# Two layers of group-normalised directional convolution scans over an image batch

A Trainium2 kernel in Tile, and a series of changes to it. Each change is traced through the code, then its result is given.

The kernel runs twelve phases over groups of eight images: row phases scan 64 rows down and up, column phases scan 128 columns right and left, for two layers. In `step` the TensorE accumulates the tap products in PSUM, and the VectorE adds bias and input and writes the row or column back into one of three SBUF slots. Apart from those in `first_group`, statistics, scaling, permutes, loads, stores and spills are entries of `agenda`, and `catch_up(done)` traces the due ones before each scan step. `in_order` chains every instruction traced through it behind the previous one on its engine, while Tile derives data dependencies and gives slots to the single-buffered tags. For a phase in `JOINED`, the down scan shares `two_row_step` with the previous phase's up scan, and `place` puts its incoming rows where rows have left.

## The inputs

The reference program's inputs, by name, type and shape:

~~~text
x: float32 [32, 48, 64, 128]
L0_conv_down_w: float32 [48, 48, 5]
L0_conv_down_b: float32 [48]
L0_conv_right_w: float32 [48, 48, 5]
L0_conv_right_b: float32 [48]
L0_conv_left_w: float32 [48, 48, 5]
L0_conv_left_b: float32 [48]
L1_conv_down_w: float32 [48, 48, 5]
L1_conv_down_b: float32 [48]
L1_conv_right_w: float32 [48, 48, 5]
L1_conv_right_b: float32 [48]
L1_conv_left_w: float32 [48, 48, 5]
L1_conv_left_b: float32 [48]
~~~

## The kernel

This version passes the check below. Parts that the changes do not touch are left out, as marked.

~~~python
from contextlib import ExitStack
import concourse.bass as bass
import concourse.tile as tile
from concourse import mybir
from concourse._compat import with_exitstack
F32 = mybir.dt.float32
AF = mybir.ActivationFunctionType
ALU = mybir.AluOpType
C = 48
ODD = 64
P = ODD + C
TAPS = 5
GROUPS = 16
GN_EPS = 1e-5
SIDES = (slice(0, C), slice(ODD, ODD + C))
GB = 8
E8 = 8
FULL = 128
NG = E8 * C // FULL
NQ = 4
LOAD = 16
DOWN, RIGHT, LEFT = range(3)
PIECES = (
# ... lines 24 to 34 left out
PRODUCTS = (
# ... lines 36 to 45 left out
BORDER = 2 * C
COLUMNS = {(0, 2, 1): BORDER, (2, 0, -1): BORDER, (0, 1, 0): FULL - C // 3}
# ... lines 48 to 62 left out
                at, to, n = a, b, m
        runs.append((c0, c1, i, p0, at, to, n))
    return runs
WEIGHT_RUNS = weight_runs()
PHASES = (
    ("rows", 0, 0),
    ("rows", 0, 1),
    ("cols", 0, 0),
    ("rows", 0, 2),
    ("rows", 0, 3),
    ("cols", 0, 1),
    ("rows", 1, 0),
    ("rows", 1, 1),
    ("rows", 1, 2),
    ("rows", 1, 3),
    ("cols", 1, 0),
    ("cols", 1, 1),
)
JOINED = (8, 9)
@with_exitstack
def kernel_body(
    ctx: ExitStack,
    tc: tile.TileContext,
    x: bass.AP,
    w: bass.AP,
    bias: bass.AP,
    mask: bass.AP,
    out: bass.AP,
):
    nc = tc.nc
    B, _, H, W = x.shape
    NK = W // E8
    NH = H // E8
    KQ = NK // NQ
    WQ = W // NQ
    N = NK * GB
    RUN = KQ * GB
    LINE = E8 * RUN
    UNIT = NH * LINE
    SLOT = 2 * NG * UNIT
    HALF = H // 2
    NGRP = B // GB
    BN = 512
    CHANNEL = H * W * GB
    PAD = 1024
    WEIGHTS = NG * NG * FULL
    PR = C * H // FULL
    NBN = PR * W // BN
    assert N == FULL and SLOT == NG * HALF * N and SLOT == 6 * UNIT
    assert GB * PR * W == 2 * SLOT and PR % E8 == 0
    cpool = ctx.enter_context(tc.tile_pool(name="cpool", bufs=1))
    stat_pool = ctx.enter_context(tc.tile_pool(name="stat", bufs=1))
    dram = ctx.enter_context(tc.tile_pool(name="dram", bufs=1, space=bass.MemoryType.DRAM))
    ps_step = ctx.enter_context(
        tc.tile_pool(name="ps_step", bufs=1, space=bass.MemoryType.PSUM)
    )
    ps_rows = ctx.enter_context(
        tc.tile_pool(name="ps_rows", bufs=1, space=bass.MemoryType.PSUM)
    )
    ps_stat = ctx.enter_context(
        tc.tile_pool(name="ps_stat", bufs=1, space=bass.MemoryType.PSUM)
    )
    def const(shape, name):
        return cpool.tile(shape, F32, tag=name, name=name)
# ... lines 127 to 144 left out
    def kept(name):
        return [
            dram.tile([C, CHANNEL + PAD], F32, tag=f"{name}{g}", name=f"{name}{g}")[:, 0:CHANNEL]
            for g in range(NGRP)
        ]
    source = [
        [
            dram.tile([E8 * NQ, C, UNIT], F32, tag=f"xin{g}", name=f"xin{g}")
            if g
            else dram.tile([C, H, NQ, LINE], F32, tag=f"xin{g}", name=f"xin{g}")
            for g in range(NGRP)
        ],
        [
            dram.tile([NQ, NH, E8 * C, LINE], F32, tag=f"mid{g}", name=f"mid{g}")
# ... lines 159 to 162 left out
    taps = [
        [dram.tile([C, TAPS, C], F32, tag=f"taps{i}{j}", name=f"taps{i}{j}") for j in range(3)]
        for i in range(2)
    ]
    spill = [
        dram.tile([2 * NG, FULL, UNIT], F32, tag=f"spill{i}", name=f"spill{i}")
        for i in range(4)
    ]
    HELD = (2, 1, 0)
    held = {
        (j, half): dram.tile([NG, FULL, UNIT], F32, tag=f"held{j}{half}", name=f"held{j}{half}")
# ... lines 174 to 176 left out
    def by_row(t, e, h0, h1, q):
        t = t.rearrange("c (i q a e n) -> e a c i q n", i=E8, q=NQ, a=NH, e=E8)[e, h0 // E8]
        t = t[:, h0 % E8 : h0 % E8 + h1 - h0]
        return t.rearrange("c i q n -> c (i q) n") if q is None else t[:, :, q]
    def x_by_row(t, e, h0, h1):
        t = t.rearrange("(i q) c (a e n) -> e a c i q n", i=E8, a=NH, e=E8)[e, h0 // E8]
        return t[:, h0 % E8 : h0 % E8 + h1 - h0].rearrange("c i q n -> c (i q) n")
    def x_by_col(t, e, j):
        return t[e * NQ + j]
    def natural_row(t, e, h0, h1):
        return t.rearrange("c h q (e n) -> e c (h q) n", e=E8)[e, :, h0 * NQ : h1 * NQ]
    def natural_put(t, r):
        t = t.rearrange("c (a i) q n -> i (c a) (q n)", i=E8)[r % E8]
        return t.rearrange("(p r) n -> r p n", r=PR // E8)[r // E8]
    def natural_col(t, e, j):
        return t.rearrange("c (a i) q n -> i q c a n", i=E8)[e, j]
    def by_quarter(t, e, h0, h1, q):
        t = t[q].rearrange("a (i c) (e n) -> e c (a i) n", i=E8, e=E8)
        return t[e, :, h0:h1]
    def by_unit(t, o, j):
        at = [(o * FULL, 0, FULL)]
        if o == NG - 1:
            at = [(6 * C, 0, 2 * C), (5 * C + C // 3, 2 * C, FULL)]
        t = t[j].rearrange("a m n -> m a n")
        return [(t[r : r + p1 - p0], p0, p1) for r, p0, p1 in at]
    def by_line(t):
        return t.rearrange("p (a n) -> p a n", a=NH)
    def x_put(t, r):
        t = t.rearrange("(i q) c (a n) -> i (c a) q n", i=E8, a=NH)[r % E8]
        return t.rearrange("(p r) q n -> r p q n", r=PR // E8)[r // E8]
    def by_col(t, e, j):
        return t.rearrange("c (i q n) -> i q c n", i=E8, q=NQ)[e, j]
    def dma(dst, src, queue=None):
        (queue or nc.sync).dma_start(dst, src)
    tail = {}
    queues = (nc.sync.engine, nc.scalar.engine)
    together = []
    def in_order(fn, *args):
        traced = nc.cur_bb.bb.instructions
        n = len(traced)
        fn(*args)
        for ins in traced[n:]:
            if ins.engine in tail:
                tc.add_manual_dep(
                    ins,
                    tail[ins.engine].name,
                    mybir.DependencyInfo(
                        mybir.DependencyClass.NoSync, mybir.DependencyReason.DATA
                    ),
                    reason="in_order",
                )
            if ins.engine in queues and "DMA" in ins.opcode:
                if fn in together and "queue" in tail:
                    tc.add_manual_dep(
                        ins,
                        tail["queue"].name,
                        mybir.DependencyInfo(
                            mybir.DependencyClass.NoSync, mybir.DependencyReason.DATA
                        ),
                        reason="together",
                    )
                tail["queue"] = ins
            tail[ins.engine] = ins
    def pieces(o):
        return [(e, c0, c1, p0) for e, c0, c1, g, p0 in PIECES if g == o]
    coeffs = {}
    def slots(k):
        return (0, 1, 2) if k % 2 == 0 else (2, 1, 0)
    def load_weights(key: str, layer: int, way: int, dma=dma):
        t = taps[layer][way]
        for j in range(TAPS):
            d, si = divmod(TAPS - 1 - j, 2)
            dma(t[:, j], w[SIDES[si], layer, way, d, SIDES[0]])
        nc.gpsimd.memset(wt[key], 0.0)
        for c0, c1, i, p0, at, to, n in WEIGHT_RUNS:
            dma(
                wt[key][p0 : p0 + c1 - c0, i, to : to + n],
                t[c0:c1].rearrange("c k m -> c (k m)")[:, at : at + n],
            )
    def sided(t):
        return t.rearrange("(c s) n -> s c n", s=2)
# ... lines 258 to 269 left out
    def load_row_masks():
        for e, c0, c1, o, p0 in PIECES:
            dma(mask_in[p0 : p0 + c1 - c0, o], mask[c0:c1, SIDES[0]])
    def make_masks():
        blocks(mask_x.rearrange("p (g n) -> p g n", g=GROUPS), E8)
        each = mask_in[:, 0]
        blocks(each.rearrange("p (g n) -> p g n", g=GROUPS), C // GROUPS)
        for e, c0, c1, o, p0 in PIECES:
            nc.gpsimd.tensor_copy(maskp[:, o, p0 : p0 + c1 - c0], each[:, c0:c1])
    def spread_row_masks():
        by = C // GROUPS
        for n in range(E8):
            nc.gpsimd.tensor_scalar(
                mask_r.rearrange("p o (g n) -> p n o g", n=E8)[:, n],
                mask_in.rearrange("p o (g n) -> p n o g", n=by)[:, 0],
                2.0 / E8,
                None,
                ALU.mult,
            )
    def stat_tile(shape, name, key):
        return stat_pool.tile(shape, F32, tag=name, name=f"{name}_{key}")
    def scaling(key, layer, g, averages, masks, slack=0):
# ... lines 292 to 294 left out
        pool = nc.gpsimd
        def average(ps, *terms):
            for k, rhs in enumerate(terms):
                for i in range(n):
                    nc.tensor.matmul(
                        ps,
                        masks[i],
                        rhs[:, i],
                        start=k == 0 and i == 0,
                        stop=k == len(terms) - 1 and i == n - 1,
                    )
        def expand(ps, *terms):
            for o in range(NG):
                for k, rhs in enumerate(terms):
                    nc.tensor.matmul(
                        ps[:, o], maskp[:, o], rhs, start=k == 0, stop=k == len(terms) - 1
                    )
        def small(name):
            return stat_tile([FULL, NG, GB], name, key)
        ps = ps_stat.tile([FULL, 2 * NG + 2, GB], F32, tag="ps_stat", name=f"ps_{key}")
        average(ps[:, 0], mean_p)
        yield
        scale, offset = (
            stat_pool.tile(
# ... lines 319 to 399 left out
        def __init__(self, key, nv):
            self.nv = nv
            self.mv = stat_tile([FULL, 1, GB, 2], "mv_x", key)
            if nv:
                self.st = stat_tile([FULL, nv, NBN * 6], "bn", key)
            if nv < GB:
                self.sum, self.neg, self.dev2 = (
                    stat_tile([FULL, GB, NBN], f"{n}_x", key)[:, nv:] for n in ("sum", "neg", "dev2")
                )
        def take(self, i, nat, b):
            for n in range(nat.shape[-1] // BN):
                at = slice(6 * (i + n), 6 * (i + n + 1))
                nc.vector.bn_stats(self.st[:, b, at], nat[:, b, n * BN : (n + 1) * BN])
        def aggregate(self, b):
            nc.vector.bn_aggr(self.mv[:, 0, b], self.st[:, b])
# ... lines 415 to 466 left out
        def __init__(self, key):
            self.st = stat_tile([FULL, NG * GB, NQ * 6], "bn", key)
        def take(self, j, g, nat, b):
            view = nat.rearrange("p (n b) -> p b n", b=GB)
            nc.vector.bn_stats(self.st[:, g * GB + b, 6 * j : 6 * (j + 1)], view[:, b])
        def __call__(self, key, slack):
            mv = stat_tile([FULL, NG, GB, 2], "mv_r", key)
            for g in range(NG):
                for b in range(GB):
                    nc.vector.bn_aggr(mv[:, g, b], self.st[:, g * GB + b])
                yield
            self.result = mv[:, :, :, 0], mv[:, :, :, 1]
    class ResultStatsA:
        def __init__(self, key):
            self.sum, self.neg, self.dev2 = (
                stat_tile([FULL, NG * GB, NQ], n, key) for n in ("sum", "neg", "dev2")
            )
# ... lines 484 to 502 left out
        def __call__(self, key, slack):
# ... lines 504 to 523 left out
            self.result = tuple(t.rearrange("p (g b) -> p g b", g=NG) for t in (mean, var))
    x_masks = [mask_x]
    r_masks = [mask_r[:, g] for g in range(NG)]
    def flat(b):
        return x[b].rearrange("c h w -> (c h w)").rearrange("(p m) -> p m", p=FULL)
    def take_in(g, r0, nat):
        n = nat.shape[-1] // W
        src = x[g * GB : (g + 1) * GB].rearrange("b c h w -> b (c h w)")
        src = src.rearrange("b (p m) -> p b m", p=FULL)
        dma(nat, src[:, :, r0 * W : (r0 + n) * W])
    def permute(nat, r0, perm, engines):
        rows = perm.shape[-1] // (W * GB)
        src = nat.rearrange("p b (r q k e) -> p r q e k b", q=NQ, k=KQ, e=E8)
        dst = perm.rearrange("p (r q e k b) -> p r q e k b", r=rows, q=NQ, e=E8, b=GB)
        for i in range(rows * NQ):
            r, q = divmod(i, NQ)
            eng = engines[i * len(engines) // (rows * NQ)]
            copy = eng.copy if eng is nc.scalar else eng.tensor_copy
            copy(dst[:, r, q], src[:, r0 + r, q])
    def put_out(g, r, perm):
        n = perm.shape[-1] // (W * GB)
        for i in range(n):
            one = perm[:, i * W * GB : (i + 1) * W * GB]
            if g:
                dma(x_put(source[0][g], r + i), one.rearrange("p (q n) -> p q n", q=NQ))
            else:
                dma(natural_put(source[0][g], r + i), one)
    def row_views(k):
        return [slot[i].rearrange("p (o h n) -> p o h n", o=NG, h=HALF) for i in slots(k)]
    def place(k, h):
        first = k
        while first in JOINED:
            first -= 1
        since = k - first
        turned = (since + 1) // 2 % 2 if h < HALF else since % 2
        c = h % HALF // E8
        return HALF // E8 - 1 - c if turned else c
    def rows_at(k, h0, h1):
        places = sorted(place(k, h) for h in range(h0, h1, E8))
        at = places[0] * E8 + h0 % E8
        assert h0 // HALF == (h1 - 1) // HALF and places[-1] - places[0] == len(places) - 1
        return row_views(k)[h0 // HALF][:, :, at : at + h1 - h0]
    def row(k, h):
        return rows_at(k, h, h + 1)[:, :, 0]
    def move_rows(k, h0, h1, to_dram, q=None):
        _, layer, g = PHASES[k]
        t = (ups if to_dram else source)[layer][g]
        for h in range(h0, h1, E8):
            end = min(h1, h + E8)
            view = rows_at(k, h, end)
            for o in range(NG):
                for e, c0, c1, p0 in pieces(o):
                    here = view[p0 : p0 + c1 - c0, o]
                    if to_dram:
                        there = by_row(t, e, h, end, q)[c0:c1]
                    else:
                        there = (x_by_row if g else natural_row)(t, e, h, end)[c0:c1]
                    if q is None:
                        here = here.rearrange("p h (q n) -> p (h q) n", q=NQ)
# ... lines 583 to 588 left out
    def take_rows(k, h0, h1, o):
        _, layer, g = PHASES[k]
        turned = h1 - h0 > E8 and place(k, h0) > place(k, h0 + E8)
        if turned:
            for h in range(h0, h1, E8):
                take_rows(k, h, h + E8, o)
            return
        view = rows_at(k, h0, h1)
        for e, c0, c1, p0 in pieces(o):
            here = view[p0 : p0 + c1 - c0, o]
            for q in range(NQ):
                dma(
                    here[:, :, q * RUN : (q + 1) * RUN],
                    by_quarter(source[layer][g], e, h0, h1, q)[c0:c1],
                )
    def scale_rows(k, h0, h1, groups=range(NG)):
        _, layer, g = PHASES[k]
        scale, offset = coeffs[layer, g]
        view = rows_at(k, h0, h1).rearrange("p o h (k b) -> p o b h k", b=GB)
        for o in groups:
            for b in range(GB):
                args = view[:, o, b], scale[:, o, b : b + 1], offset[:, o, b : b + 1]
                nc.scalar.activation(
                    args[0], args[0], AF.Identity, bias=args[2], scale=args[1]
                )
    def scale_at_once(k, h0, h1, eng, o0=0, o1=NG):
        _, layer, g = PHASES[k]
        view = rows_at(k, h0, h1)[:, o0:o1]
        view = view.rearrange("p o h (k b) -> p o (h k) b", b=GB)
        for t, op in zip(coeffs[layer, g], (ALU.mult, ALU.add)):
            t = t[:, o0:o1].unsqueeze(2).to_broadcast([FULL, o1 - o0, (h1 - h0) * NK, GB])
            eng.tensor_tensor(view, view, t, op)
    UNITS = [(g, half) for g in range(NG) for half in range(2)]
    def quarter(k, j):
        return slot[slots(k)[j % 3]].rearrange("p (o s n) -> p s o n", s=2, o=NG)
    def load_unit(k, j, i, a0=0, a1=NH, e0=0, e1=E8, queue=None):
        _, layer, pair = PHASES[k]
        o, half = UNITS[i]
        part = slice(a0 * LINE, a1 * LINE)
        for e, c0, c1, p0 in pieces(o):
            if not e0 <= e < e1:
                continue
            dma(
                quarter(k, j)[p0 : p0 + c1 - c0, half, o, part],
                by_col(ups[layer][2 * pair + half], e, j)[c0:c1, part],
                queue,
            )
    turns = [0]
    def send_row(k, h, wanted):
        here = row(k - 1, h)
        for e, c0, c1, o, p0 in PIECES:
            if e not in wanted:
                continue
            for i, d0, d1, to, q0 in PIECES:
# ... lines 643 to 651 left out
    def send_rest(k, wanted):
        for e in wanted:
            for h in range(E8 - 1, -1, -1):
                send_row(k, h, (e,))
    together += [send_row, send_rest]
    def hold_queue(k):
        nc.scalar.copy(junk[:, BN - 1 :], quarter(k, 0)[:, 0, 0, RUN : RUN + 1])
    def spill_unit(k, i, back):
        _, layer, pair = PHASES[k]
        o, half = UNITS[i]
        here, there = quarter(k, 0)[:, half, o], spill[2 * layer + pair][i]
        if back:
            dma(here, there)
        else:
            dma(there, here)
# ... lines 667 to 680 left out
    def add_residual(k, j, i, nat, eng=nc.gpsimd):
        o, half = UNITS[i]
        unit = quarter(k, j)[:, half, o]
        eng.tensor_tensor(unit, unit, nat, ALU.add)
    def keep_result(k, j, i):
        _, layer, pair = PHASES[k]
        o, half = UNITS[i]
        for there, p0, p1 in by_unit(source[1][2 * pair + half], o, j):
            dma(there, by_line(quarter(k, j)[:, half, o])[p0:p1])
    def by_image(t):
        return t.rearrange("p (a e k b) -> p a b k e", a=NH, e=E8, b=GB)
    def by_w(t):
        return t.rearrange("p (a b k e) -> p a b k e", a=NH, b=GB, e=E8)
    def permute_unit(k, j, i, perm, engines):
        o, half = UNITS[i]
        src = by_image(quarter(k, j)[:, half, o])
        for a in range(NH):
            eng = engines[a % len(engines)]
            copy = eng.copy if eng is nc.scalar else eng.tensor_copy
            copy(by_w(perm)[:, a], src[:, a])
    def in_output(j, g, e):
        t = out[g * GB : (g + 1) * GB].rearrange("b c (a e) w -> e (c a) b w", e=E8)
        return t[e, :, :, j * WQ : (j + 1) * WQ]
    def store_result(k, j, i, perm):
        pair = PHASES[k][2]
        o, half = UNITS[i]
        for n, (e, c0, c1, p0) in enumerate(pieces(o)):
            dst = in_output(j, 2 * pair + half, e)[c0 * NH : c1 * NH]
            src = perm[p0 : p0 + c1 - c0].rearrange("p (a b n) -> p a b n", a=NH, b=GB)
            queue = nc.scalar if n % 2 and k == len(PHASES) - 1 else nc.sync
            dma(dst.rearrange("(c a) b n -> c a b n", a=NH), src, queue)
    def hold_result(j, i, perm):
        o, half = UNITS[i]
        dma(held[j, half][o], perm, nc.scalar)
    def let_result(j, half, e):
        src = held[j, half].rearrange("o p (a b n) -> (o p a) b n", a=NH, b=GB)
        for n, c0, c1, g, p0 in PIECES:
            if n == e:
                at = (g * FULL + p0) * NH
                dma(in_output(j, half, e)[c0 * NH : c1 * NH], src[at : at + (c1 - c0) * NH])
    def step(key, weights, b_at, src, inp, dst, whole, part):
        ps = [
            ps_step.tile([FULL, 2 * N], F32, tag=f"step{o}", name=f"step{o}_{key}")
            for o in range(NG)
        ]
        left = [sum(1 for p in PRODUCTS if p[1] == o) for o in range(NG)]
        seen = [0] * NG
        for i, o, s in PRODUCTS:
            seen[o] += 1
            m = COLUMNS.get((i, o, s), FULL)
            at = FULL * (o - NG * s - i + 1)
            nc.tensor.matmul(
                part(whole(ps[o])[0:m], -s),
                weights[:, i, at : at + m],
                part(src(i), s),
                start=seen[o] == 1,
                stop=seen[o] == left[o],
            )
            if seen[o] == left[o]:
                layer, way = b_at
                to, sums, term = dst(o), whole(ps[o]), inp(o)
                todo = [(to, sums, term)]
                if isinstance(term, tuple):
                    todo = [(to[:, c], sums[:, c], term[c]) for c in range(len(term))]
                for to, sums, term in todo:
                    nc.vector.scalar_tensor_tensor(
                        to, sums, bd[:, o, layer, way : way + 1], term, ALU.add, ALU.add
                    )
    def row_step(k, h, prev, inp, name):
        _, layer, g = PHASES[k]
        def part(t, s):
            return t[:, max(0, s) * GB : N + min(0, s) * GB]
        step(
            f"{layer}{g}{name}{h}",
            wt[f"down{layer}"],
            (layer, DOWN),
            lambda i: prev[:, i],
            lambda o: inp[:, o],
            lambda o: row(k, h)[:, o],
            lambda ps: ps[:, 0:N],
            part,
        )
    def beside(a, b):
        shift = b.offset - a.offset
        assert a.ap == b.ap and shift > 0
        return bass.AP(a.tensor, a.offset, [a.ap[0], (shift, 2), *a.ap[1:]])
    def two_row_step(ku, hu, kd, hd):
        _, layer, g = PHASES[ku]
        first = slots(ku)[0] < slots(kd)[0]
        def both(u, d, o):
            return beside(*((u[:, o], d[:, o]) if first else (d[:, o], u[:, o])))
        def inp(o):
            if hu:
                return both(row(ku, hu - 1), row(kd, hd), o)
            pair = last.rearrange("p (o n) -> p o n", o=NG)[:, o], row(kd, hd)[:, o]
            return pair if first else pair[::-1]
        def part(t, s):
            return t[:, :, max(0, s) * GB : N + min(0, s) * GB]
        step(
            f"{layer}{g}u{hu}d{hd}",
            wt[f"down{layer}"],
            (layer, DOWN),
            lambda i: both(row(ku, hu + 1), row(kd, hd - 1), i),
            inp,
            lambda o: both(row(ku, hu), row(kd, hd), o),
            lambda ps: ps.rearrange("p (c n) -> p c n", c=2),
            part,
        )
    def col_step(k, way, v0, v1):
        _, layer, pair = PHASES[k]
        def col(v):
            kb, e = divmod(v, E8)
            j, kk = divmod(kb, KQ)
            view = slot[slots(k)[j % 3]].rearrange(
                "p (o m e k b) -> p o e k m b", o=NG, e=E8, k=KQ, b=GB
            )
            return lambda o: view[:, o, e, kk]
        def part(t, s):
            t = t.rearrange("p (s a) b -> p s a b", s=2)
            return t[:, :, max(0, s) : NH + min(0, s)] if s else t
        step(
            f"{layer}{pair}{'drl'[way]}{v1}",
            wt["right" if way == RIGHT else "left"],
            (layer, way),
            col(v0),
            col(v1),
            col(v1),
            lambda ps: ps[:, 0:N].rearrange("p (m b) -> p m b", b=GB),
            part,
        )
    def scans(k):
        if PHASES[k][0] == "rows":
            if k not in JOINED:
                for h in range(1, H):
                    yield 1, lambda h=h: row_step(k, h, row(k, h - 1), row(k, h), "d")
            end = last.rearrange("p (o n) -> p o n", o=NG)
            for h in range(H - 2, -1, -1):
                if k + 1 in JOINED:
                    yield 2, lambda h=h: two_row_step(k, h, k + 1, H - 1 - h)
                else:
                    yield 1, lambda h=h: row_step(
                        k, h, row(k, h + 1), row(k, h - 1) if h else end, "u"
                    )
        else:
            for v in range(1, W):
                yield 1, lambda v=v: col_step(k, RIGHT, v - 1, v)
            for v in range(W - 2, -1, -1):
                yield 1, lambda v=v: col_step(k, LEFT, v + 1, v)
    agenda = []
    def at(t, fn, *args):
        agenda.append((t, len(agenda), fn, args))
    def spread(t, gen, every):
        def go(t):
            if next(gen, "end") != "end":
                at(t + every, go, t + every)
                agenda.sort(key=lambda a: a[:2])
        at(t, go, t)
    def plan_input(g, times, work, lag, nats, perms):
        stats = InputStats(f"x{g}", 0)
        rows = nats[0].shape[-1] // W
        ahead, pieces_of = len(nats), rows * W // BN
        per = rows * W * GB // perms[0].shape[-1]
        for j, t in enumerate(times):
            nat = nats[j % ahead]
            if j == 0 and g > 1:
                at(t - 7, take_in, g, 0, nat)
            for i in range(per):
                perm, r = perms[i % len(perms)], i * rows // per
                at(t + i * work / per, permute, nat, r, perm, [nc.gpsimd])
                at(t + i * work / per + 4, put_out, g, rows * j + r, perm)
            at(t + lag, stats.take_others, pieces_of * j, nat)
            if j + ahead < len(times):
                free = t + 7
                at(free, take_in, g, rows * (j + ahead), nat)
        spread(t + work + lag + (0, 2, 40, 32)[g], scaling(f"x{g}", 0, g, stats, x_masks, (0, 0, 8, 8)[g]), 1)
    def plan_rows(k, t0, prev):
        down, up = (2 if k in JOINED else 1), (2 if k + 1 in JOINED else 1)
        t_up = t0 + down * (H - 1)
        if k == 1:
            ahead, scaled = (-34, -18, -3, 12), (-12, -2, 17, 33)
        elif prev == "cols":
            ahead, scaled = (-28, -12, 4, 20), (-13, 3, 19, 35)
        else:
            ahead, scaled = (-54, -43, 0, 11), (-22, -8, 16, 30)
        if k in JOINED:
            for i in range(H // E8):
                h, t = i * E8, t0 + 2 * i * E8
                for o in range(NG):
                    at(t - 34 + 2 * o, take_rows, k, h, h + E8, o)
                at(t - 17, scale_rows, k, h, h + E8)
        elif k:
            for i in range(4):
                if PHASES[k][1]:
                    for o in range(NG):
                        t = t0 + ahead[i] - 2 + 3 * o
                        at(t, take_rows, k, i * LOAD, (i + 1) * LOAD, o)
                else:
                    at(t0 + ahead[i], move_rows, k, i * LOAD, (i + 1) * LOAD, False)
                at(t0 + scaled[i], scale_rows, k, i * LOAD, (i + 1) * LOAD)
        cuts = list(range(0, H + 1, E8))
        following = PHASES[k + 1][0] == "cols"
        seam = following and follows(k + 1)
        if seam:
            cuts = cuts[2:]
            end = t_up + up * (H - 1)
            at(end - E8, move_rows, k, E8, 2 * E8, True, 0)
            for h in range(E8 - 1, -1, -1):
                at(end - h, send_row, k + 1, h, range(0, E8 // 2))
            at(end, send_rest, k + 1, range(E8 // 2, E8))
            for q in range(1, NQ):
                at(end + 0.1 if q == 1 else end + 1.6, move_rows, k, 0, 2 * E8, True, q)
        for h0, h1 in zip(cuts, cuts[1:]):
            t = t_up + up * (H - 1 - h0)
            if k == 0:
                t += 16 if h0 >= HALF else 68
            elif up == 2:
                t += 1
            elif not following:
                t = t_up + 29 + 5 * (H - h1) / E8 + (34 if h1 <= HALF else 0)
            at(t, move_rows, k, h0, h1, True)
        at(
            t_up,
            nc.gpsimd.tensor_copy,
            last.rearrange("p (o n) -> p o n", o=NG),
            row(k, H - 1),
        )
    def follows(k):
        _, layer, pair = PHASES[k]
        return PHASES[k - 1] == ("rows", layer, 2 * pair + 1)
    def plan_cols(k, t0, prev):
        _, layer, pair = PHASES[k]
        n = 2 * NG
        after = prev == "cols"
        if follows(k):
            at(t0 + 1.2, hold_queue, k)
        for i in range(n):
            if follows(k) and UNITS[i][1] == 1:
                other = nc.gpsimd
                at(t0 - 31 + i, load_unit, k, 0, i, 4, NH, 0, E8, other)
                at(t0 - 13 + i, load_unit, k, 0, i, 2, 4, 0, E8, other)
                at(t0 - 6 + i / n, load_unit, k, 0, i, 1, 2, 0, E8, other)
            else:
                early = 30 if after else 46 if k == 2 else 58 if k - 1 in JOINED else 70
                at(t0 - early + 2 * i, load_unit, k, 0, i)
            if follows(k):
                queue = nc.sync if UNITS[i][1] else nc.scalar
                at(t0 + 1.5, load_unit, k, 1, i, 0, NH, 0, E8, queue)
            else:
                at(t0 + (3 if after else -24 + 2 * i), load_unit, k, 1, i)
            at(t0 + (38 if after else 8) + 2 * i, load_unit, k, 2, i)
            at(t0 + 33 + 2 * i, spill_unit, k, i, False)
            at(t0 + 50 + 2 * i, load_unit, k, 3, i)
        final = k == len(PHASES) - 1
        left = t0 + W - 1
        end = left + W - 1
        for i in range(n):
            t = left + 64 + 2 * i if layer == 0 else left + 39.5 + 4.5 * i
            at(t, spill_unit, k, i, True)
        units = []
        for n_done, j in enumerate((3, 2, 1, 0)):
            first, every = left + 34 + 32 * n_done, 4.5
            if j == 0 and PHASES[k + 1 if not final else k][0] == "rows":
                first, every = end + 29, 6
            units += [(first + every * i, j, i) for i in range(n)]
        stats = None
        if layer == 0:
            stats = ResultStatsV(f"r{2 * pair}"), ResultStatsA(f"r{2 * pair + 1}")
        tiles = [stage[:, i] for i in range(4)]
        if layer:
            tiles += spare_tiles[0 : 2 if final else 1]
        n = len(tiles)
        direct = [u for u in units if not (final and u[1] == 0)]
        for u, (t, j, i) in enumerate(direct):
            nat = tiles[u % n]
            o, half = UNITS[i]
            if u < n:
                at(left + 16, load_residual, k, j, i, nat)
            if layer == 0:
                if u >= n:
                    at(max(direct[u - n][0] + 3, t - 21), load_residual, k, j, i, nat)
                at(t, add_residual, k, j, i, nat)
                at(t + 4, keep_result, k, j, i)
                unit = quarter(k, j)[:, half, o]
                if half == 0:
                    for b in range(GB):
                        at(t + 5 + b, stats[0].take, j, o, unit, b)
                else:
                    at(t + 1, stats[1].take, j, o, unit)
            else:
                at(t, add_residual, k, j, i, nat)
                at(t + 2.5, permute_unit, k, j, i, nat, (nc.gpsimd, nc.scalar, nc.scalar))
                if final or j not in HELD:
                    at(t + 4.5, store_result, k, j, i, nat)
                else:
                    at(t + 4.5, hold_result, j, i, nat)
                if final and j == 1:
                    at(t + 4.7, load_residual, k, 0, i, last_tiles(k)[i])
                if u >= 2 and u - 2 + n < len(direct):
                    at(t + 4.6, load_residual, k, *direct[u - 2 + n][1:], tiles[(u - 2) % n])
        if layer == 0:
            t = units[-1][0] + 14
            g = 2 * pair
            spread(t, scaling(f"r{g}", 1, g, stats[0], r_masks, 8), 1)
            spread(t + 20, scaling(f"r{g + 1}", 1, g + 1, stats[1], r_masks, 8), 1)
        if layer:
            at(left + 10, nc.scalar.copy, junk[:, BN - 1 :], quarter(k, 3)[:, 0, 0, RUN - 1 : RUN])
        if layer and not final:
            todo = [(j, half, e) for j in HELD for half in range(2) for e in range(E8)]
            for n, what in enumerate(todo):
                at(end + 63 + 1.9 * n, let_result, *what)
        if final:
            at(end + 4, last_results, k)
    def last_tiles(k):
        s = slot[slots(k)[2]].rearrange("p (i n) -> p i n", i=2 * NG)
        return [s[:, i] for i in range(2 * NG)]
    def last_results(k):
        for i, nat in enumerate(last_tiles(k)):
            perm = (*(stage[:, n] for n in range(4)), *spare_tiles)[i]
            add_residual(k, 0, i, nat, nc.vector)
            permute_unit(k, 0, i, perm, (nc.scalar, nc.gpsimd, nc.vector))
            store_result(k, 0, i, perm)
    starts, end = [], 0
    for k, (kind, *_) in enumerate(PHASES):
        n = (H if kind == "rows" else W) - 1
        starts.append(end - 2 * n if k in JOINED else end)
        end = starts[-1] + (2 if k in JOINED else 1) * n + (2 if k + 1 in JOINED else 1) * n
    for k, (kind, layer, _) in enumerate(PHASES):
        (plan_rows if kind == "rows" else plan_cols)(k, starts[k], PHASES[k - 1][0])
    def wide_nat(i0, n):
        return arena[:, i0 : i0 + GB * n * W].rearrange("p (b m) -> p b m", b=GB)
    tiles = [stage[:, i] for i in range(4)]
    nats1 = [wide_nat(2 * SLOT + i * UNIT * 2, 4) for i in range(4)]
    plan_input(1, [starts[0] + 44 + 7.5 * j for j in range(6)], 5, 1, nats1, tiles[2:4])
    nats = [wide_nat(3 * SLOT, 4)]
    times = [starts[1] + 24 + 9.5 * j for j in range(6)]
    plan_input(2, times, 6, 6, nats, tiles[2:4])
    times = [starts[2] + 60 + 13.5 * j for j in range(6)]
    plan_input(3, times, 6, 6, nats, tiles[2:4])
    def more_weights(key, layer, way):
        load_weights(key, layer, way)
    at(starts[1] + 20, load_row_masks)
    at(starts[1] + 40, spread_row_masks)
    at(starts[1] + 50, more_weights, "right", 0, RIGHT)
    at(starts[1] + 54, more_weights, "left", 0, LEFT)
    at(starts[3] + 50, more_weights, "down1", 1, DOWN)
    at(starts[6] + 50, more_weights, "right", 1, RIGHT)
    at(starts[6] + 54, more_weights, "left", 1, LEFT)
    def first_group():
        def aside(dst, src):
            dma(dst, src, nc.scalar)
        shift = wt["left"].rearrange("p i n -> p (i n)")
        start = 7 * C // 3
        span = 2 * FULL + start - C // 3 - ODD
        SETS = ((0, C), (ODD, ODD + C))
        def selects(piece, s=0):
            e, c0, c1, o, p0 = piece
            at = s * (span + FULL)
            at += span if c0 and p0 else start - p0 + c0
            return shift[:, at : at + FULL]
        rows = PR // 2
        four = E8 // 2
        n = W * GB
        parts = [wide_nat(SLOT + i * SLOT, rows) for i in range(2)]
        top = wide_nat(3 * SLOT, four)
        turned = stage[:, 2:4].rearrange("p i n -> p (i n)").rearrange("p (r n) -> p r n", n=n)
        stats = InputStats("x0", GB)
        free = WEIGHTS + 2 * n
        zeros = early[:, free : free + NG * FULL + 6]
        free += NG * FULL + 6
        kernel = early[:, free : free + TAPS * C + 6]
        def load_kernel():
            nc.vector.memset(kernel, 0.0)
            nc.vector.memset(zeros, 0.0)
            for j in range(TAPS):
                d, si = divmod(TAPS - 1 - j, 2)
                to = kernel[0:C, j * C : (j + 1) * C]
                dma(to, w[SIDES[si], 0, DOWN, d, SIDES[0]], nc.scalar if j % 2 else nc.sync)
            dma(kernel[0:C, TAPS * C :], bias[0:C].rearrange("c l k -> c (l k)"), nc.scalar)
# ... lines 1059 to 1087 left out
        def place_kernel(i):
            ps = ps_rows.tile([FULL, BN], F32, tag=f"rows{i}", name=f"rows{i}")
# ... lines 1090 to 1116 left out
        def put_rows(*engines):
            for eng in engines:
                r, perm = order[put[0]], tiles[put[0]]
                put[0] += 1
                permute(parts[r // rows], r % rows, perm, (eng,))
                put_out(0, r, perm)
        def rows_by_product(s, o):
            ps = ps_rows.tile([FULL, four * N], F32, tag=f"rows{o}", name=f"rows{o}_{s}")
# ... lines 1125 to 1139 left out
        def scale_shared(h0, h1):
            scale_rows(0, h0, h1, range(1))
            for o in range(1, NG):
                scale_at_once(0, h0, h1, pool, o, o + 1)
# ... lines 1144 to 1170 left out
        for b in range(GB):
            stats.take(NBN // 2, parts[1], b)
            stats.aggregate(b)
        put_rows(act, pool, act)
        for _ in scaling("x0", 0, 0, stats, x_masks):
            pass
        scale_at_once(0, 0, 2, nc.vector)
# ... lines 1178 to 1182 left out
        for h in (12, 16, 20, 24, 32, 40, 48, 56):
            end = h + (four if h < 24 else E8)
            move_rows(0, h, end, False)
            if h < 40:
                scale_shared(h, end)
        take_in(1, 0, nats1[0])
    in_order(first_group)
    for h in (4, 6):
# ... lines 1191 to 1193 left out
    for j in range(1, 4):
        at(starts[0] + 22 + j, take_in, 1, 4 * j, nats1[j])
    at(starts[0] + 26, scale_at_once, 0, 48, 56, nc.gpsimd)
    at(starts[0] + 33, scale_at_once, 0, 56, 64, nc.gpsimd)
    agenda.sort(key=lambda a: a[:2])
    done = 0
    def catch_up(t):
        while agenda and agenda[0][0] <= t:
            _, _, fn, args = agenda.pop(0)
            in_order(fn, *args)
    for k in range(len(PHASES)):
        for units, one in scans(k):
            catch_up(done)
            in_order(one)
            done += units
    catch_up(float("inf"))
_WAYS = ("down", "right", "left")
def _weights(np, inputs):
    w = np.zeros((P, 2, 3, 3, P), np.float32)
    b = np.zeros((P, 2, 3), np.float32)
    for layer in range(2):
        for way, name in enumerate(_WAYS):
            taps = np.asarray(inputs[f"L{layer}_conv_{name}_w"]).transpose(2, 1, 0)
            bias = np.asarray(inputs[f"L{layer}_conv_{name}_b"])
            for so in range(2):
                b[SIDES[so], layer, way] = bias
                for si in range(2):
                    for d in range(3):
                        k = 2 * (d - 1) + si - so + TAPS // 2
                        if 0 <= k < TAPS:
                            w[SIDES[si], layer, way, d, SIDES[so]] = taps[k]
    return w, b
def _group_mask(np):
    group = np.full(P, -1)
    for s in SIDES:
        group[s] = np.arange(C) // (C // GROUPS)
    same = (group[:, None] == group[None, :]) & (group[:, None] >= 0)
    return np.where(same, np.float32(GROUPS / (2 * C)), np.float32(0))
def kernel(**inputs):
# ... lines 1233 to 1239 left out
    args = [
        nc.dram_tensor(name, a.shape, mybir.dt.from_np(a.dtype), kind="ExternalInput").ap()
        for name, a in arrays.items()
    ]
    args.append(nc.dram_tensor("out_0", x.shape, F32, kind="ExternalOutput").ap())
# ... lines 1245 to 1249 left out
~~~

## The check

Each version is built for the chip and then run in the instruction-level simulator with its race detector on. The run must end, and the outputs must be finite and agree with the reference within bounds. A version can fail by a data race (a PSUM bank conflict among them), a semaphore race, a deadlock, NaN or inf, wrong values, a read of memory that it has not written, or a refusal by the build. The simulator fills memory that was never written with NaN and refuses most reads of bytes that still belong to an earlier tile. Tile gives a tile its slot at its first write; tiles of one tag take their slots in the order in which the code first writes them, while other ready work may be reordered; a deadlock over slots is found when the kernel is built.

## Change 1, to the kernel above

~~~diff
--- before.py
+++ after.py
@@ -604,7 +604,7 @@
     def scale_rows(k, h0, h1, groups=range(NG)):
         _, layer, g = PHASES[k]
         scale, offset = coeffs[layer, g]
-        view = rows_at(k, h0, h1).rearrange("p o h (k b) -> p o b h k", b=GB)
+        view = rows_at(k, h0, h1).rearrange("p o h (k b) -> p o b (h k)", b=GB)
         for o in groups:
             for b in range(GB):
                 args = view[:, o, b], scale[:, o, b : b + 1], offset[:, o, b : b + 1]
@@ -842,17 +842,17 @@
         per = rows * W * GB // perms[0].shape[-1]
         for j, t in enumerate(times):
             nat = nats[j % ahead]
-            if j == 0 and g > 1:
-                at(t - 7, take_in, g, 0, nat)
+            if g > 1:
+                at(t - 7, take_in, g, rows * j, nat)
             for i in range(per):
                 perm, r = perms[i % len(perms)], i * rows // per
                 at(t + i * work / per, permute, nat, r, perm, [nc.gpsimd])
                 at(t + i * work / per + 4, put_out, g, rows * j + r, perm)
             at(t + lag, stats.take_others, pieces_of * j, nat)
-            if j + ahead < len(times):
-                free = t + 7
-                at(free, take_in, g, rows * (j + ahead), nat)
-        spread(t + work + lag + (0, 2, 40, 32)[g], scaling(f"x{g}", 0, g, stats, x_masks, (0, 0, 8, 8)[g]), 1)
+            if g == 1 and j + ahead < len(times):
+                at(t + 7, take_in, g, rows * (j + ahead), nat)
+        t += work + lag + (0, 2, 32, 5)[g]
+        spread(t, scaling(f"x{g}", 0, g, stats, x_masks, (0, 0, 8, 0)[g]), 1)
     def plan_rows(k, t0, prev):
         down, up = (2 if k in JOINED else 1), (2 if k + 1 in JOINED else 1)
         t_up = t0 + down * (H - 1)
@@ -862,6 +862,8 @@
             ahead, scaled = (-28, -12, 4, 20), (-13, 3, 19, 35)
         else:
             ahead, scaled = (-54, -43, 0, 11), (-22, -8, 16, 30)
+            if not PHASES[k][1]:
+                ahead = (-46, -32, 0, 11)
         if k in JOINED:
             for i in range(H // E8):
                 h, t = i * E8, t0 + 2 * i * E8
@@ -940,7 +942,7 @@
         for n_done, j in enumerate((3, 2, 1, 0)):
             first, every = left + 34 + 32 * n_done, 4.5
             if j == 0 and PHASES[k + 1 if not final else k][0] == "rows":
-                first, every = end + 29, 6
+                first, every = (end + 29, 6) if pair else (first, 7)
             units += [(first + every * i, j, i) for i in range(n)]
         stats = None
         if layer == 0:
@@ -1012,9 +1014,11 @@
     nats1 = [wide_nat(2 * SLOT + i * UNIT * 2, 4) for i in range(4)]
     plan_input(1, [starts[0] + 44 + 7.5 * j for j in range(6)], 5, 1, nats1, tiles[2:4])
     nats = [wide_nat(3 * SLOT, 4)]
-    times = [starts[1] + 24 + 9.5 * j for j in range(6)]
+    times = [starts[1] + 28 + 16 * j for j in range(3)]
+    times += [starts[2] + 60 + 13 * j for j in range(3)]
     plan_input(2, times, 6, 6, nats, tiles[2:4])
-    times = [starts[2] + 60 + 13.5 * j for j in range(6)]
+    times = [starts[2] + 100 + 13 * j for j in range(3)]
+    times += [starts[3] + 42 + 13 * j for j in range(3)]
     plan_input(3, times, 6, 6, nats, tiles[2:4])
     def more_weights(key, layer, way):
         load_weights(key, layer, way)
~~~

It merges two loop dimensions in `scale_rows`, splits group 2 and 3 input work across phases, and retimes their scaling, row loads and the first column pair's last units. Two things are to be checked: whether group 2's last reads of `sum_x`, `neg_x` and `dev2_x` precede group 3's first writes to those tags, and whether `scaling` for `r1` releases its shared stat tiles before `x3` writes them.

Group 2's six pieces stand at 154, 170, 186, 312, 325 and 338. The loop leaves `t` at 338, so `t += work + lag + (0, 2, 32, 5)[g]` starts `scaling` for `x2` at 382. Group 3's first piece stands at 352 and its `take_others` at 358, 24 units earlier. The `stat` pool has `bufs=1`, so the `neg_x` tile of `x3` needs the one slot that the tile of `x2` keeps until `scaling` has read it.

`in_order` queues that generator's gpsimd work (`pool = nc.gpsimd`) behind the `permute` of group 3's second piece, at 365. That `permute` needs the `take_in` at 358, which refills `nats[0]`. The refill must follow the reads of the first `take_others`, and that call is blocked on the slot. One slot, one holder, one waiter: the circle is closed.

`r1` starts at 544 + 14 + 20 = 578 and `x3` at 574 + 17 = 591, 13 units later, where `r0` has 20 before `r1`. If `r1` is not through within 13 steps, their overlap on the one-slot `ps_stat` is a second fault, but the agenda reaches 358 first.

Verdict: it deadlocks.

Result: the version deadlocked.

~~~text
DeadlockException: Deadlock detected!
Tile neg_x_x3_129 (needed by I-7258, InstActivation from kernel.py::439) is waiting for a slot of tag 'neg_x' of pool 'stat' (bufs=1); all of that tag's slots are held by neg_x_x2_125.
If the tiles on a line above must be live at the same time, raise bufs= for their tag or give some of them another tag.
  line 1249, in kernel: with tile.TileContext(nc) as tc:
~~~

## Change 2, to the kernel above

This one passes the check and is taken as given; a later change starts from it.

~~~diff
--- before.py
+++ after.py
@@ -604,7 +604,7 @@
     def scale_rows(k, h0, h1, groups=range(NG)):
         _, layer, g = PHASES[k]
         scale, offset = coeffs[layer, g]
-        view = rows_at(k, h0, h1).rearrange("p o h (k b) -> p o b h k", b=GB)
+        view = rows_at(k, h0, h1).rearrange("p o h (k b) -> p o b (h k)", b=GB)
         for o in groups:
             for b in range(GB):
                 args = view[:, o, b], scale[:, o, b : b + 1], offset[:, o, b : b + 1]
@@ -718,7 +718,7 @@
             if n == e:
                 at = (g * FULL + p0) * NH
                 dma(in_output(j, half, e)[c0 * NH : c1 * NH], src[at : at + (c1 - c0) * NH])
-    def step(key, weights, b_at, src, inp, dst, whole, part):
+    def step(key, weights, b_at, src, inp, dst, whole, part, turn=lambda t: t):
         ps = [
             ps_step.tile([FULL, 2 * N], F32, tag=f"step{o}", name=f"step{o}_{key}")
             for o in range(NG)
@@ -730,9 +730,9 @@
             m = COLUMNS.get((i, o, s), FULL)
             at = FULL * (o - NG * s - i + 1)
             nc.tensor.matmul(
-                part(whole(ps[o])[0:m], -s),
+                part(turn(whole(ps[o]))[0:m], -s),
                 weights[:, i, at : at + m],
-                part(src(i), s),
+                part(turn(src(i)), s),
                 start=seen[o] == 1,
                 stop=seen[o] == left[o],
             )
@@ -764,18 +764,21 @@
         shift = b.offset - a.offset
         assert a.ap == b.ap and shift > 0
         return bass.AP(a.tensor, a.offset, [a.ap[0], (shift, 2), *a.ap[1:]])
+    def lines(t):
+        return t.rearrange("p (m b) -> p m b", b=GB)
     def two_row_step(ku, hu, kd, hd):
         _, layer, g = PHASES[ku]
         first = slots(ku)[0] < slots(kd)[0]
         def both(u, d, o):
-            return beside(*((u[:, o], d[:, o]) if first else (d[:, o], u[:, o])))
+            u, d = lines(u[:, o]), lines(d[:, o])
+            return beside(*((u, d) if first else (d, u)))
         def inp(o):
             if hu:
                 return both(row(ku, hu - 1), row(kd, hd), o)
-            pair = last.rearrange("p (o n) -> p o n", o=NG)[:, o], row(kd, hd)[:, o]
+            pair = lines(last.rearrange("p (o n) -> p o n", o=NG)[:, o]), lines(row(kd, hd)[:, o])
             return pair if first else pair[::-1]
         def part(t, s):
-            return t[:, :, max(0, s) * GB : N + min(0, s) * GB]
+            return t[:, max(0, s) : NK + min(0, s)]
         step(
             f"{layer}{g}u{hu}d{hd}",
             wt[f"down{layer}"],
@@ -783,8 +786,9 @@
             lambda i: both(row(ku, hu + 1), row(kd, hd - 1), i),
             inp,
             lambda o: both(row(ku, hu), row(kd, hd), o),
-            lambda ps: ps.rearrange("p (c n) -> p c n", c=2),
+            lambda ps: ps.rearrange("p (c m b) -> p c m b", c=2, b=GB),
             part,
+            lambda t: t.rearrange("p c m b -> p m c b"),
         )
     def col_step(k, way, v0, v1):
         _, layer, pair = PHASES[k]
@@ -842,17 +846,17 @@
         per = rows * W * GB // perms[0].shape[-1]
         for j, t in enumerate(times):
             nat = nats[j % ahead]
-            if j == 0 and g > 1:
-                at(t - 7, take_in, g, 0, nat)
+            if g > 1:
+                at(t - 7, take_in, g, rows * j, nat)
             for i in range(per):
                 perm, r = perms[i % len(perms)], i * rows // per
                 at(t + i * work / per, permute, nat, r, perm, [nc.gpsimd])
                 at(t + i * work / per + 4, put_out, g, rows * j + r, perm)
             at(t + lag, stats.take_others, pieces_of * j, nat)
-            if j + ahead < len(times):
-                free = t + 7
-                at(free, take_in, g, rows * (j + ahead), nat)
-        spread(t + work + lag + (0, 2, 40, 32)[g], scaling(f"x{g}", 0, g, stats, x_masks, (0, 0, 8, 8)[g]), 1)
+            if g == 1 and j + ahead < len(times):
+                at(t + 7, take_in, g, rows * (j + ahead), nat)
+        t += work + lag + (0, 2, 2, 5)[g]
+        spread(t, scaling(f"x{g}", 0, g, stats, x_masks, (0, 0, 8, 0)[g]), 1)
     def plan_rows(k, t0, prev):
         down, up = (2 if k in JOINED else 1), (2 if k + 1 in JOINED else 1)
         t_up = t0 + down * (H - 1)
@@ -862,6 +866,8 @@
             ahead, scaled = (-28, -12, 4, 20), (-13, 3, 19, 35)
         else:
             ahead, scaled = (-54, -43, 0, 11), (-22, -8, 16, 30)
+            if not PHASES[k][1]:
+                ahead = (-46, -32, 0, 11)
         if k in JOINED:
             for i in range(H // E8):
                 h, t = i * E8, t0 + 2 * i * E8
@@ -940,7 +946,7 @@
         for n_done, j in enumerate((3, 2, 1, 0)):
             first, every = left + 34 + 32 * n_done, 4.5
             if j == 0 and PHASES[k + 1 if not final else k][0] == "rows":
-                first, every = end + 29, 6
+                first, every = (end + 29, 6) if pair else (first, 7)
             units += [(first + every * i, j, i) for i in range(n)]
         stats = None
         if layer == 0:
@@ -978,7 +984,7 @@
                 if u >= 2 and u - 2 + n < len(direct):
                     at(t + 4.6, load_residual, k, *direct[u - 2 + n][1:], tiles[(u - 2) % n])
         if layer == 0:
-            t = units[-1][0] + 14
+            t = units[-1][0] + (14 if pair else 70)
             g = 2 * pair
             spread(t, scaling(f"r{g}", 1, g, stats[0], r_masks, 8), 1)
             spread(t + 20, scaling(f"r{g + 1}", 1, g + 1, stats[1], r_masks, 8), 1)
@@ -1012,9 +1018,11 @@
     nats1 = [wide_nat(2 * SLOT + i * UNIT * 2, 4) for i in range(4)]
     plan_input(1, [starts[0] + 44 + 7.5 * j for j in range(6)], 5, 1, nats1, tiles[2:4])
     nats = [wide_nat(3 * SLOT, 4)]
-    times = [starts[1] + 24 + 9.5 * j for j in range(6)]
+    times = [starts[1] + 28 + 16 * j for j in range(3)]
+    times += [starts[2] + 60 + 13 * j for j in range(3)]
     plan_input(2, times, 6, 6, nats, tiles[2:4])
-    times = [starts[2] + 60 + 13.5 * j for j in range(6)]
+    times = [starts[2] + 106 + 13 * j for j in range(3)]
+    times += [starts[3] + 42 + 13 * j for j in range(3)]
     plan_input(3, times, 6, 6, nats, tiles[2:4])
     def more_weights(key, layer, way):
         load_weights(key, layer, way)
~~~

## Change 3, on top of change 2

~~~diff
--- before.py
+++ after.py
@@ -718,7 +718,7 @@
             if n == e:
                 at = (g * FULL + p0) * NH
                 dma(in_output(j, half, e)[c0 * NH : c1 * NH], src[at : at + (c1 - c0) * NH])
-    def step(key, weights, b_at, src, inp, dst, whole, part, turn=lambda t: t):
+    def step(key, weights, b_at, src, inp, dst, whole, part):
         ps = [
             ps_step.tile([FULL, 2 * N], F32, tag=f"step{o}", name=f"step{o}_{key}")
             for o in range(NG)
@@ -730,9 +730,9 @@
             m = COLUMNS.get((i, o, s), FULL)
             at = FULL * (o - NG * s - i + 1)
             nc.tensor.matmul(
-                part(turn(whole(ps[o]))[0:m], -s),
+                part(whole(ps[o])[0:m], -s),
                 weights[:, i, at : at + m],
-                part(turn(src(i)), s),
+                part(src(i), s),
                 start=seen[o] == 1,
                 stop=seen[o] == left[o],
             )
@@ -778,7 +778,7 @@
             pair = lines(last.rearrange("p (o n) -> p o n", o=NG)[:, o]), lines(row(kd, hd)[:, o])
             return pair if first else pair[::-1]
         def part(t, s):
-            return t[:, max(0, s) : NK + min(0, s)]
+            return t[:, :, max(0, s) : NK + min(0, s)]
         step(
             f"{layer}{g}u{hu}d{hd}",
             wt[f"down{layer}"],
@@ -788,7 +788,6 @@
             lambda o: both(row(ku, hu), row(kd, hd), o),
             lambda ps: ps.rearrange("p (c m b) -> p c m b", c=2, b=GB),
             part,
-            lambda t: t.rearrange("p c m b -> p m c b"),
         )
     def col_step(k, way, v0, v1):
         _, layer, pair = PHASES[k]
~~~

It removes the `turn` argument from `step`, so the paired-row matmuls walk row, line and image in the order in which `both` and `whole` give them. Two things are to be checked: whether `part` in `two_row_step` now slices the line dimension of both operands, and whether the matmul's PSUM output and moving operand pair the same row, line and image.

`whole` still gives the PSUM tile as `p c m b`, with 2 rows, 16 lines and 8 images. `both` gives `p c m b` too: `beside` puts `(shift, 2)` between the partition entry and the line and image entries of `lines`. The new `t[:, :, max(0, s) : NK + min(0, s)]` skips partition and row and cuts the third axis, so it cuts lines on both operands. The earlier slice cut the second axis, which was the line axis only after `turn`.

For `s` = 1 the source keeps lines 1 to 15 and the output, called with `-s`, keeps lines 0 to 14. Each side streams 2 × 15 × 8 = 240 elements in the order row, line, image, so element n pairs the same row and image one line apart. For `s` = 0 both stream 256, which is 1,024 bytes of a 2 KiB bank.

The Trainium skill's PSUM page states that a matmul without `first_mm` adds or overwrites by a written bit, kept on trn2 per 32-partition quadrant and fp32 column, so the order in which the columns are walked leaves each sum alone. `row_step` and `col_step` never passed `turn`; its default returned its argument, so their operands are unchanged.

Verdict: it passes the check.

Result: the version passed the check.

## Change 4, on top of change 3

~~~diff
--- before.py
+++ after.py
@@ -764,21 +764,18 @@
         shift = b.offset - a.offset
         assert a.ap == b.ap and shift > 0
         return bass.AP(a.tensor, a.offset, [a.ap[0], (shift, 2), *a.ap[1:]])
-    def lines(t):
-        return t.rearrange("p (m b) -> p m b", b=GB)
     def two_row_step(ku, hu, kd, hd):
         _, layer, g = PHASES[ku]
         first = slots(ku)[0] < slots(kd)[0]
         def both(u, d, o):
-            u, d = lines(u[:, o]), lines(d[:, o])
-            return beside(*((u, d) if first else (d, u)))
+            return beside(*((u[:, o], d[:, o]) if first else (d[:, o], u[:, o])))
         def inp(o):
             if hu:
                 return both(row(ku, hu - 1), row(kd, hd), o)
-            pair = lines(last.rearrange("p (o n) -> p o n", o=NG)[:, o]), lines(row(kd, hd)[:, o])
+            pair = last.rearrange("p (o n) -> p o n", o=NG)[:, o], row(kd, hd)[:, o]
             return pair if first else pair[::-1]
         def part(t, s):
-            return t[:, :, max(0, s) : NK + min(0, s)]
+            return t[:, :, max(0, s) * GB : N + min(0, s) * GB]
         step(
             f"{layer}{g}u{hu}d{hd}",
             wt[f"down{layer}"],
@@ -786,7 +783,7 @@
             lambda i: both(row(ku, hu + 1), row(kd, hd - 1), i),
             inp,
             lambda o: both(row(ku, hu), row(kd, hd), o),
-            lambda ps: ps.rearrange("p (c m b) -> p c m b", c=2, b=GB),
+            lambda ps: ps.rearrange("p (c n) -> p c n", c=2),
             part,
         )
     def col_step(k, way, v0, v1):
~~~

It drops `lines` and lets `two_row_step` view each row as one flat run of `N` elements, with shifts counted in multiples of `GB`. Two things are to be checked: whether the slices in `part` select the same elements of each row for every shift `s`, and whether the tuple from `inp` at `hu` equal to 0 matches the shapes of `to[:, c]` and `sums[:, c]`.

A row holds `N` = 128 contiguous elements, line times 8 plus image. In the version it starts from, `part` cut lines `max(0, s)` to `NK + min(0, s)`. The new slice has the same bounds times `GB`: for `s` = 1 the source is [8, 128) and the output [0, 120), which is lines 1 to 15 and 0 to 14. For `s` = -1 the two ranges change places, and for `s` = 0 both are [0, 128). The cut is on the third axis of `p c n`, so it applies inside each of the two rows, and for a shift of 1 or -1 both operands stream 2 × 120 elements, row by row.

At `hu` equal to 0 `inp` returns two `[128, 128]` views, one of `last` and one of `row(kd, hd)`. `to` and `sums` are now `p c n`, so `to[:, c]` and `sums[:, c]` are `[128, 128]` as well. For `ku` = 7, `first` is 2 < 0, false: `both` orders down then up, and `pair[::-1]` does the same. For `ku` = 8 it is 0 < 2, and both put up first. The three operands of `scalar_tensor_tensor` agree.

Verdict: it passes the check.

Result: the version passed the check.
